# A change to a kernel

A Trainium2 kernel in raw Bass. Each change is traced through the code before it is run; then its result is given, and at the end why.

## The inputs

From the reference program:

~~~python
kernel_name = 'mk_macaron_d1_jaxref_r8_2dbc9f'
~~~

The reference program's inputs, by name, type and shape:

~~~text
L0_attn_q: float32 [2, 512, 512]
L0_attn_w_qkv: float32 [6144, 512]
L0_attn_w_dense: float32 [512, 4096]
L0_ffn_gate_w: float32 [16, 512]
L0_ffn_w_gate_up: float32 [16, 256, 512]
L0_ffn_w_down: float32 [16, 512, 128]
L0_ffn_shared_w_gate_up: float32 [1024, 512]
L0_ffn_shared_w_down: float32 [512, 512]
~~~

## The kernel

This version passes the check below. Parts that the changes do not touch are left out, as marked.

~~~python
from contextlib import ExitStack
from collections import namedtuple
import concourse.bass as bass
from concourse import mybir
F32 = mybir.dt.float32
F32R = mybir.dt.float32r
U32 = mybir.dt.uint32
I32 = mybir.dt.int32
ALU = mybir.AluOpType
ACT = mybir.ActivationFunctionType
AX_X = mybir.AxisListType.X
P = 128
BATCH, SEQ, HID = 2, 512, 512
TOK = BATCH * SEQ
TT = TOK // P
HC = HID // P
NEXP, INTER = 16, 128
NSH = 4
HALF = TT // BATCH
SLOTS = NSH * BATCH
BEFORE = 4
TILES = (2 * TOK + NEXP * (P - 1)) // P
WORDS = TILES // 4 + 1
LOADED_HALF = NEXP // 2 * 16
ROUNDED = 12582912.0
EARLY = (1, 8)
RING = 4
GU = HC * 2 * INTER
FRONT = 2 * INTER
FW = GU + HID
KV, G, D = 8, 4, 128
ST = SEQ // P
SCORE_SCALE = float(D) ** -0.5
MASKED = -1.0e30
EPS = 1e-5
TRI = [P * i * (i + 1) // 2 for i in range(ST + 1)]
COL = [0, 512, 896, 1152]
PARTS = ((0, 0), (0, 1), (1, 0))
def build(nc, x_in, ffn_w, gate_w, wq, wkv, wd, out):
    keep = ExitStack()
    with keep:
        def sb(name, shape, dt, stack=keep):
            return stack.enter_context(nc.sbuf_tensor(name, shape, dt))
        def pair(name, shape, stack=keep):
            return [sb(f"{name}_hi", shape, F32R, stack), sb(f"{name}_lo", shape, F32R, stack)]
        def sem(name):
            return keep.enter_context(nc.semaphore(name))
        def sems(prefix, names):
            return namedtuple("Sems", names)(*[sem(f"{prefix}_{n}") for n in names.split()])
        bank = [keep.enter_context(nc.psum_tensor(f"bank{i}", [P, 512], F32)) for i in range(8)]
        x = sb("x", [P, TT, HID], F32)
        xnT = pair("xnT", [P, HC, TOK])
        ident = sb("ident", [P, P], F32)
        gw_raw = sb("gw_raw", [P, HC, NEXP], F32)
# ... lines 55 to 66 left out
        earlier = sb("earlier", [P, NEXP, NEXP], F32)
# ... lines 68 to 139 left out
        x_rows = nc.dram_tensor("x_rows", [TILES * P, HID], F32).ap()
        y_rows = nc.dram_tensor("y_rows", [TILES * P, HID], F32).ap()
        loaded = sems("loaded", "x0 x1 x2 x3 gate q kv d")
        consts = sems("consts", "mem ident below earlier counts fold zero causal0 causal")
        NORMS = 3
        norm = [sems(f"norm{n}", "var root mul transposed hi lo") for n in range(NORMS)]
# ... lines 146 to 149 left out
        ffn = [sems(f"ffn{n}", "gu_hi gu_lo dn_hi dn_lo g_mm u_mm silu mul act_hi act_lo d_mm added")
               for n in range(2)]
# ... lines 152 to 157 left out
        att = sems("att", "w_hi w_lo proj_mm proj_hi proj_out s_mm masked exp inv normed t_mm t_hi t_lo "
                          "pv_mm pv_hi pv_lo o_mm added")
        stored = sem("stored")
        def wait(eng, s, value):
            if isinstance(value, int) and value <= 0:
                return
            eng.wait_ge(s, value)
        block = keep.enter_context(nc.Block())
        def down_weights(e):
            return wdn_late if e == NSH - 1 else wdn
        def norm_bank(n, t):
            if n == 1:
                return t if t < HALF else 2 * (t % 2)
            return 4 + t % 4
        def copies(n, k, count):
            return 16 * (n * len(range(k, TILES, RING)) + count)
        def places(eng, it, loads=False):
            word = eng.value_load(tile_w[0:1, bass.ds(it, 1)], min_val=0, max_val=NEXP ** (RING + 2) - 1)
            at = [(word >> 4 * k & NEXP - 1) * FW for k in range(RING + 2)]
            if not loads:
                return at, None
            return at, [((word >> 4 * k + 3 & 1) + 1) * LOADED_HALF for k in range(RING + 2)]
        def tile_steps(eng, step, loads=False):
            at, there = places(eng, 0, loads)
            for k in range(4):
                step(0, k, at, there)
            with eng.Fori(1, TILES // 4) as it:
                at, there = places(eng, it, loads)
                for k in range(4):
                    step(it, k, at, there)
            at, there = places(eng, TILES // 4, loads)
            for k in range(TILES % 4 + 1):
                step(TILES // 4, k, at, there)
        def exists(s, first, last):
            return first <= s <= last if isinstance(s, int) else True
        def att_slots(eng, slot):
            for k in range(8):
                slot(0, k)
            with eng.Fori(1, KV - 1) as g:
                for k in range(8):
                    slot(g, k)
            for k in range(8 + 1):
                slot(KV - 1, k)
        def att_tail(slot):
            for k in range(8 + 1, 8 + 5):
                slot(KV - 1, k)
        def o_bank(u):
            return bank[(0, 1, 3, 2)[u - UNITS - 1] if isinstance(u, int) and u > UNITS else 2]
        UNITS = KV * BATCH * G
        PROJ_AHEAD = 4
        QPOS = (0, 1, 3, 5)
        def qpos(u, r, among=QPOS):
            return r if isinstance(u, int) and u >= UNITS - G else among[r]
        XPOS = (None, 2, 4, 6)
        def first_cuts(cut, first=0, last=2 + G):
            flat = "p c d -> p (c d)"
            for n, (w, raw) in enumerate([(wks, raw_kv[:, 0]), (wvs, raw_kv[:, 1])]
                                         + [(wqs[r], raw_q[:, r]) for r in range(G)]):
                if first <= n < last:
                    cut(w[0][:].rearrange(flat), w[1][:].rearrange(flat), raw.rearrange(flat), n + 1)
        def cuts(g, k, cut):
            flat = "p c d -> p (c d)"
            base = 6 + 10 * g
            if k == 4:
                for r in range(G):
                    n = base + 3 + r if exists(8 * g + k, 0, UNITS - 9) else base + 1 + r
                    cut(wds[r][0][:], wds[r][1][:], raw_d[:, r], n)
            if exists(8 * g + k, 0, UNITS - 9):
                if k == 3:
                    cut(wks[0][:].rearrange(flat), wks[1][:].rearrange(flat), raw_kv[:, 0].rearrange(flat), base + 1)
                    cut(wvs[0][:].rearrange(flat), wvs[1][:].rearrange(flat), raw_kv[:, 1].rearrange(flat), base + 2)
                if 4 <= k <= 7:
                    r = k - 4
                    cut(wqs[r][0][:].rearrange(flat), wqs[r][1][:].rearrange(flat), raw_q[:, r].rearrange(flat),
                        base + 7 + r)
        @block.sync
        def _(sp):
            xv = x_in.rearrange("(t p) h -> p t h", p=P)
            for pair_at, s in enumerate((loaded.x0, loaded.x1, loaded.x2, loaded.x3)):
                part = slice(2 * pair_at, 2 * pair_at + 2)
                sp.dma_start(x[:, part, :], xv[:, part, :]).then_inc(s, 16)
            sp.dma_start(gw_raw[:], gate_w).then_inc(loaded.gate, 16)
            def load_shared(n, e):
                f = ffn[n]
                if e >= 2:
                    sp.wait_ge(f.dn_hi, e - 1)
                    sp.wait_ge(f.dn_lo, e - 1)
                sp.dma_start(raw_w[e % 2][:], ffn_w[NEXP + e]).then_inc(raw_loaded[e % 2], 16)
            def load_tile(n, it, k):
                j = 4 * it + k
                wait(sp, moe[n].x_mm, j - RING + 1)
                sp.dma_start(xn[:, k, :], x_rows[bass.ds(j * P, P), :]).then_inc(tile_in[k], 16)
            def store_tile(n, it, k):
                j = 4 * it + k
                sp.wait_ge(moe[n].y_out, j + 1)
                sp.dma_start(y_rows[bass.ds(j * P, P), :], xn[:, RING + k, :]).then_inc(tile_out[k], 16)
            def feed_forward(n):
                if n == 1:
                    sp.wait_ge(att.pv_mm, UNITS)
                for e in range(2):
                    load_shared(n, e)
                if n == 1:
                    sp.wait_ge(att.o_mm, UNITS)
                if n == 0:
                    sp.wait_ge(consts.zero, 1)
                    sp.dma_start(x_rows.rearrange("(j p) h -> p j h", p=P),
                                 experts[:, (NEXP - 1) * FW:(NEXP - 1) * FW + HID].unsqueeze(1).to_broadcast([P, TILES, HID])
                                 ).then_inc(route[n].cleared, 16)
                def load_expert(e):
                    sp.dma_start(experts[:, e * FW:(e + 1) * FW], ffn_w[e]).then_inc(moe[n].weights, 16)
                for e in range(NEXP // 2):
                    if n == 0 and e == 4:
                        load_shared(n, 2)
                    load_expert(e)
                if n == 1:
                    load_shared(n, 2)
                sp.wait_ge(moe[n].weights, LOADED_HALF)
                if n == 0:
                    sp.wait_ge(route[n].cleared, 16)
                for e in range(NEXP // 2, NEXP // 2 + EARLY[n]):
                    load_expert(e)
                sp.wait_ge(route[n].scattered, 2 * TT * 16)
                for k in range(4):
                    load_tile(n, 0, k)
                left = range(NEXP // 2 + EARLY[n], NEXP)
                for e in left[:1]:
                    load_expert(e)
                load_tile(n, 1, 0)
                for e in left[1:3]:
                    load_expert(e)
                load_tile(n, 1, 1)
                for e in left[3:]:
                    load_expert(e)
                for k in range(4):
                    store_tile(n, 0, k)
                    if k < 2:
                        load_tile(n, 1, k + 2)
                with sp.Fori(2, TILES // 4) as it:
                    for k in range(4):
                        load_tile(n, it, k)
                        store_tile(n, it - 1, k)
                last = TILES // 4
                for k in range(4):
                    if k < TILES % 4:
                        load_tile(n, last, k)
                    store_tile(n, last - 1, k)
                for k in range(TILES % 4):
                    if k == TILES % 4 - 2:
                        sp.wait_ge(moe[n].gu_mm, TILES)
                        load_shared(n, 3)
                    store_tile(n, last, k)
            feed_forward(0)
            sp.wait_ge(moe[0].y_mm, TILES)
            sp.dma_start(raw_kv[:], wkv[0]).then_inc(loaded.kv, 16)
            sp.dma_start(raw_q[:], wq[0]).then_inc(loaded.q, 16)
            sp.dma_start(raw_d[:], wd[0]).then_inc(loaded.d, 16)
            with sp.Fori(1, KV) as g:
                wait(sp, att.w_hi, 6 + 10 * (g - 1))
                wait(sp, att.w_lo, 6 + 10 * (g - 1))
                sp.dma_start(raw_kv[:], wkv[bass.ds(g, 1)].rearrange("a p k c d -> (a p) k c d")).then_inc(loaded.kv, 16)
                sp.dma_start(raw_q[:], wq[bass.ds(g, 1)].rearrange("a p r c d -> (a p) r c d")).then_inc(loaded.q, 16)
                wait(sp, att.w_hi, 6 + 10 * (g - 1) + 6)
                wait(sp, att.w_lo, 6 + 10 * (g - 1) + 6)
                sp.dma_start(raw_d[:], wd[bass.ds(g, 1)].rearrange("a p r h -> (a p) r h")).then_inc(loaded.d, 16)
            feed_forward(1)
            for t in range(TT):
                sp.wait_ge(ffn[1].added, HALF * (SLOTS - 2) + t + 1)
                sp.dma_start(out[t * P:(t + 1) * P, :], x[:, t, :]).then_inc(stored, 16)
            sp.wait_ge(stored, TT * 16)
        @block.gpsimd
        def _(pool):
            nc.gpsimd.memset(experts[:, (NEXP - 1) * FW:(NEXP - 1) * FW + HID], 0.0).then_inc(consts.zero, 1)
            nc.gpsimd.memset(ident[:], 0.0).then_inc(consts.mem, 1)
            nc.gpsimd.memset(ones[:], 1.0).then_inc(consts.mem, 1)
            nc.gpsimd.memset(below[:], 1.0).then_inc(consts.mem, 1)
            nc.gpsimd.memset(earlier[:], 1.0).then_inc(consts.mem, 1)
            nc.gpsimd.iota(counts_i[:], pattern=[[1, TILES + 3]], base=0, channel_multiplier=0).then_inc(consts.mem, 1)
            nc.gpsimd.memset(fold[:], 0.0).then_inc(consts.mem, 1)
            pool.wait_ge(consts.mem, 6)
            nc.gpsimd.affine_select(out=ident[:], in_=ident[:], compare_op=ALU.not_equal, fill=1.0, base=0,
                                    pattern=[[-1, P]], channel_multiplier=1).then_inc(consts.ident, 1)
            nc.gpsimd.affine_select(out=below[:], in_=below[:], compare_op=ALU.is_gt, fill=0.0, base=0,
                                    pattern=[[1, P]], channel_multiplier=-1).then_inc(consts.below, 1)
            nc.gpsimd.affine_select(out=earlier[:], in_=earlier[:], compare_op=ALU.is_gt, fill=0.0, base=0,
                                    pattern=[[1, NEXP], [-1, NEXP]], channel_multiplier=0).then_inc(consts.earlier, 1)
            for m in range(2):
                wait(pool, consts.fold, m)
                nc.gpsimd.affine_select(out=fold[:], in_=fold[:], compare_op=ALU.not_equal, fill=1.0, base=-m * NEXP,
                                        pattern=[[-1, NEXP]], channel_multiplier=1).then_inc(consts.fold, 1)
            nc.gpsimd.tensor_copy(counts[:], counts_i[:]).then_inc(consts.counts, 1)
            def low_gu(n, e):
                pool.wait_ge(ffn[n].gu_hi, e + 1)
                nc.gpsimd.tensor_tensor(wgu[1][:].rearrange("p c k i -> p (c k i)"), raw_w[e % 2][:, 0:GU],
                                        wgu[0][:].bitcast(F32).rearrange("p c k i -> p (c k i)"),
                                        ALU.subtract).then_inc(ffn[n].gu_lo, 1)
            def low_dn(n, e):
                pool.wait_ge(ffn[n].dn_hi, e + 1)
                nc.gpsimd.tensor_tensor(wdn[1][:], raw_w[e % 2][:, GU:FW], wdn[0][:].bitcast(F32),
                                        ALU.subtract).then_inc(ffn[n].dn_lo, 1)
            def routed(n):
                base = n * TILES
                def back(par, at, count):
                    pool.wait_ge(tile_part.back_hi, base + count)
                    nc.gpsimd.tensor_tensor(tback[par][1][:], experts[:, bass.ds(at + FRONT, GU - FRONT)],
                                            tback[par][0][:].bitcast(F32),
                                            ALU.subtract).then_inc(tile_part.back_lo, 1)
                def step(it, k, at, there):
                    j, par = 4 * it + k, k % 2
                    if exists(j, 0, TILES - 2):
                        back(1 - par, at[k + 2], j + 2)
                pool.wait_ge(route[n].table, 1)
                back(0, places(pool, 0)[0][1], 1)
                low_dn(n, BEFORE // 2)
                tile_steps(pool, step)
            def feed_forward(n):
                low_gu(n, 0)
                pool.wait_ge(route[n].rows, 1)
                if n == 0:
                    pool.wait_ge(route[n].cleared, 16)
                for t in range(TT):
                    for m in range(2):
                        nc.gpsimd.indirect_dma_start(
                            out=x_rows, out_offset=bass.IndirectOffsetOnAxis(ap=rows[:, t, m:m + 1], axis=0),
                            in_=xn[:, t, :], in_offset=None).then_inc(route[n].scattered, 16)
                routed(n)
                for k in range(RING):
                    pool.wait_ge(tile_out[k], copies(n + 1, k, 0))
                pool.wait_ge(moe[n].y_mm, TILES)
                for t in range(TT):
                    for m in range(2):
                        nc.gpsimd.indirect_dma_start(
                            out=yg[:, t, m, :], out_offset=None, in_=y_rows,
                            in_offset=bass.IndirectOffsetOnAxis(ap=rows[:, t, m:m + 1], axis=0)
                        ).then_inc(gathered[t], 16)
                    if n == 0 and t >= HALF - 1:
                        first_cuts(low_part, t - HALF + 1, t - HALF + 2)
            def slot(g, k):
                u = 8 * g + k
                r = k % 4
                if exists(u, 0, UNITS - 1):
                    for i in (3, 2, 0, 1):
                        if i == 3:
                            wait(pool, att.inv, u + 1)
                        s = sp_[k % 2][:, TRI[i]:TRI[i + 1]]
                        nc.gpsimd.tensor_tensor(s, s, pinv[k % 2][:, i:i + 1].to_broadcast([P, P * (i + 1)]),
                                                ALU.mult).then_inc(att.normed, 1)
                cuts(g, k, low_part)
            def low_part(hi, lo, raw, count):
                wait(pool, att.w_hi, count)
                nc.gpsimd.tensor_tensor(lo, raw, hi.bitcast(F32), ALU.subtract).then_inc(att.w_lo, 1)
            feed_forward(0)
            first_cuts(low_part, HALF + 1)
            nc.gpsimd.memset(causal[:], 0.0).then_inc(consts.causal0, 1)
            pool.wait_ge(consts.causal0, 1)
            nc.gpsimd.affine_select(out=causal[:, 384:512], in_=causal[:, 384:512], compare_op=ALU.is_ge, fill=MASKED,
                                    base=0, pattern=[[-1, P]], channel_multiplier=1).then_inc(consts.causal, 1)
            att_slots(pool, slot)
            feed_forward(1)
        @block.scalar
        def _(act):
            def roots(n, h):
                act.wait_ge(norm[n].var, h + 1)
                part = slice(HALF * h, HALF * h + HALF)
                nc.scalar.activation(root[:, part], rvar[:, part], ACT.Sqrt).then_inc(norm[n].root, 1)
            def turned_norm(n, h):
                for t in range(HALF * h, HALF * h + HALF):
                    act.wait_ge(norm[n].transposed, t + 1)
                    nc.scalar.activation(xnT[0][:, :, t * P:(t + 1) * P],
                                         bank[norm_bank(n, t)][:].rearrange("p (c t) -> p c t", c=HC),
                                         ACT.Copy).then_inc(norm[n].hi, 1)
            def router(n):
                for b in range(BATCH):
                    act.wait_ge(route[n].logits, b + 1)
                    nc.scalar.activation(logT[b], bank[1 + 2 * b][0:2 * NEXP, :],
                                         ACT.Copy).then_inc(route[n].out, 1)
            def weigh(n):
                act.wait_ge(route[n].sub, 1)
                nc.scalar.activation(ratio[:], below_top[:], ACT.Exp).then_inc(route[n].exp, 1)
            def cut_gu(n, e):
                f = ffn[n]
                act.wait_ge(raw_loaded[e % 2], 16 * (n * NSH // 2 + e // 2 + 1))
                wait(act, f.u_mm, 2 * e)
                nc.scalar.activation(wgu[0][:].rearrange("p c k i -> p (c k i)"), raw_w[e % 2][:, 0:GU],
                                     ACT.Copy).then_inc(f.gu_hi, 1)
            def cut_dn(n, e):
                f = ffn[n]
                if e < NSH - 1:
                    wait(act, f.d_mm, 4 * 2 * e)
                nc.scalar.activation(down_weights(e)[0][:], raw_w[e % 2][:, GU:FW], ACT.Copy).then_inc(f.dn_hi, 1)
            def gate(n, s):
                f = ffn[n]
                act.wait_ge(f.g_mm, s + 1)
                wait(act, f.act_lo, s - 1)
                if s == 1:
                    act.wait_ge(route[n].turned, 1)
                nc.scalar.activation(sg[s % 2][:], bank[s % 2][:], ACT.Silu).then_inc(f.silu, 1)
            def high(n, s):
                f = ffn[n]
                act.wait_ge(f.mul, s + 1)
                wait(act, f.d_mm, 4 * (s - 1))
                nc.scalar.activation(ab[s % 2][0][:], sg[s % 2][:], ACT.Copy).then_inc(f.act_hi, 1)
            def shared(n, first, last):
                for s in range(first, last):
                    gate(n, s)
                    if s % 2 and s // 2 + 1 < NSH:
                        cut_gu(n, s // 2 + 1)
                    if s == SLOTS - 3:
                        cut_dn(n, NSH - 1)
                    high(n, s)
                    if s == 2:
                        cut_dn(n, 1)
# ... lines 469 to 471 left out
                def turned(par, count):
                    act.wait_ge(m.x_mm, count)
                    nc.scalar.activation(xT[par][0][:].rearrange("p c t -> p (c t)"), bank[2 + par][:],
                                         ACT.Copy).then_inc(m.x_out, 1)
                def front(at):
                    nc.scalar.activation(tfront[0][:], experts[:, bass.ds(at, FRONT)],
                                         ACT.Copy).then_inc(tile_part.front_hi, 1)
                def back(par, at, there):
                    act.wait_ge(m.weights, there)
                    nc.scalar.activation(tback[par][0][:], experts[:, bass.ds(at + FRONT, GU - FRONT)],
                                         ACT.Copy).then_inc(tile_part.back_hi, 1)
# ... lines 483 to 506 left out
            def high_part(hi, lo, raw, count):
                nc.scalar.activation(hi, raw, ACT.Copy).then_inc(att.w_hi, 1)
            def attention():
                def high_parts(g, k):
                    u = 8 * g + k
                    if k == 3 and exists(u, 0, UNITS - 9):
                        act.wait_ge(loaded.kv, 16 * (g + 2))
                        act.wait_ge(att.proj_mm, PROJ_AHEAD + 7 * (2 * g) + XPOS[2] + 1)
                    if 4 <= k <= 7 and exists(u, 0, UNITS - 9):
                        act.wait_ge(loaded.q, 16 * (g + 2))
                        act.wait_ge(att.proj_mm, PROJ_AHEAD + 7 * (2 * g + (k - 1) // 4) + QPOS[(k - 1) % 4] + 1)
                    if k == 4:
                        act.wait_ge(loaded.d, 16 * (g + 1))
                        wait(act, att.o_mm, u - 4)
                    cuts(g, k, high_part)
                def turned_hi(u, n, lo_col, hi_col, b):
                    act.wait_ge(att.t_mm, 3 * u + n + 1)
                    if n == 0:
                        wait(act, att.pv_mm, u)
                    if n == 2:
                        nc.scalar.activation(pT_last[:], bank[b][:, hi_col - lo_col:hi_col - lo_col + P], ACT.Copy)
                    nc.scalar.activation(pT[0][:, lo_col:hi_col], bank[b][:, 0:hi_col - lo_col],
                                         ACT.Copy).then_inc(att.t_hi, 1)
                def query(src):
                    nc.scalar.activation(q_first[:], src[:, 0:P], ACT.Copy)
                    nc.scalar.activation(qT[0][:, P:], src[:, P:], ACT.Copy).then_inc(att.proj_hi, 1)
                def key(b):
                    nc.scalar.activation(k_first[b][:], bank[0][:, 0:P], ACT.Copy)
                    nc.scalar.activation(kT[b][0][:], bank[0][:], ACT.Copy).then_inc(att.proj_hi, 1)
                def value(b):
                    nc.scalar.activation(v_last[b][:], bank[0][:, 3 * P:], ACT.Copy)
                    nc.scalar.activation(vv[b][0][:, 0:3, :].rearrange("p c d -> p (c d)"), bank[0][:, 0:3 * P],
                                         ACT.Copy).then_inc(att.proj_hi, 1)
# ... lines 540 to 564 left out
                        turned_norm(1, 1)
                    if r in (1, 3) and exists(u, 0, UNITS - 5):
                        act.wait_ge(att.proj_mm, PROJ_AHEAD + 7 * quad + XPOS[r] + 1)
                        if r == 1:
                            key(1 - b)
                        else:
                            value(1 - b)
                    if k < 8:
                        high_parts(g, k)
                turned_norm(1, 0)
                act.wait_ge(att.proj_mm, 1)
                key(0)
                act.wait_ge(att.proj_mm, 3)
                query(bank[4])
                act.wait_ge(att.proj_mm, 4)
                value(0)
                att_slots(act, slot)
            def feed_forward(n):
                roots(2 * n, 0)
                if n == 1:
                    act.wait_ge(att.o_mm, UNITS)
                if n == 0:
                    act.wait_ge(loaded.gate, 16)
                    nc.scalar.activation(gw[:, :, 0, :], gw_raw[:], ACT.Copy).then_inc(route[n].gate_hi, 1)
                cut_gu(n, 0)
                turned_norm(2 * n, 0)
                roots(2 * n, 1)
                cut_dn(n, 0)
                turned_norm(2 * n, 1)
                shared(n, 0, 1)
                router(n)
                shared(n, 1, 2)
                weigh(n)
                shared(n, 2, BEFORE)
                gate(n, BEFORE)
                routed(n)
                high(n, BEFORE)
                shared(n, BEFORE + 1, SLOTS - 2)
                if n == 0:
                    act.wait_ge(loaded.kv, 16)
                    first_cuts(high_part, 0, 2)
                shared(n, SLOTS - 2, SLOTS - 1)
                if n == 0:
                    act.wait_ge(loaded.q, 16)
                    first_cuts(high_part, 2)
                gate(n, SLOTS - 1)
                if n == 0:
                    roots(1, 0)
                high(n, SLOTS - 1)
# ... lines 614 to 617 left out
        def _(dve):
            def statistics(n, h):
# ... lines 620 to 622 left out
                def then(ins):
                    count[0] += 1
                    ins.then_inc(norm_chain, 1)
                    dve.wait_ge(norm_chain, count[0])
                if n == 1:
                    dve.wait_ge(ffn[0].added, HALF * (SLOTS - 1 + h))
                if n == 2:
                    dve.wait_ge(att.added, UNITS - HALF * (1 - h))
                for t in range(HALF * h, HALF * h + HALF):
                    if n == 0 and t % 2 == 0:
                        dve.wait_ge((loaded.x0, loaded.x1, loaded.x2, loaded.x3)[t // 2], 16)
                    nc.vector.bn_stats(stats[:, t, :], x[:, t, :]).then_inc(norm_chain, 1)
                    count[0] += 1
                for t in range(HALF * h, HALF * h + HALF):
                    dve.wait_ge(norm_chain, count[0] - HALF + 1 + t % HALF)
                    nc.vector.bn_aggr(mv[:, t, :], stats[:, t, :]).then_inc(norm_chain, 1)
                count[0] += HALF
                dve.wait_ge(norm_chain, count[0])
                then(nc.vector.tensor_scalar(veps[:, part], mv[:, part, 1], EPS, None, ALU.add))
                nc.vector.reciprocal(rvar[:, part], veps[:, part]).then_inc(s.var, 1)
                return then
            def scaled(n, h, then):
                s = norm[n]
                part = slice(HALF * h, HALF * h + HALF)
                dve.wait_ge(s.root, h + 1)
                then(nc.vector.tensor_tensor(newt[:, part], root[:, part], root[:, part], ALU.mult))
                then(nc.vector.tensor_tensor(newt[:, part], newt[:, part], veps[:, part], ALU.mult))
                then(nc.vector.tensor_scalar(newt[:, part], newt[:, part], -0.5, 1.5, ALU.mult, ALU.add))
                then(nc.vector.tensor_tensor(rstd[:, part], newt[:, part], root[:, part], ALU.mult))
                for t in range(HALF * h, HALF * h + HALF):
                    nc.vector.tensor_scalar(xn[:, t, :], x[:, t, :], mv[:, t, 0:1], rstd[:, t:t + 1], ALU.subtract,
                                            ALU.mult).then_inc(s.mul, 1)
            def normalise(n, h):
                scaled(n, h, statistics(n, h))
            def turned_norm(n, h):
                s = norm[n]
                for t in range(HALF * h, HALF * h + HALF):
                    dve.wait_ge(s.hi, t + 1)
                    nc.vector.tensor_tensor(xnT[1][:, :, t * P:(t + 1) * P],
                                            bank[norm_bank(n, t)][:].rearrange("p (c t) -> p c t", c=HC),
                                            xnT[0][:, :, t * P:(t + 1) * P].bitcast(F32),
                                            ALU.subtract).then_inc(s.lo, 1)
            def router(n):
                s = route[n]
                count = [0]
                def then(ins):
                    count[0] += 1
                    ins.then_inc(s.chain, 1)
                    dve.wait_ge(s.chain, count[0])
                logits = bank[7][:, 0:TT * NEXP].rearrange("p (t e) -> p t e", e=NEXP)
                dve.wait_ge(s.turned, 1)
                then(nc.vector.tensor_copy(scores[:], logits))
                for t in range(TT):
                    last = nc.vector.max(top8[:, t, :], scores[:, t, :])
                then(last)
                for t in range(TT):
                    last = nc.vector.max_index(idx8[:, t, :], top8[:, t, :], scores[:, t, :])
                then(last)
                then(nc.vector.tensor_copy(idxf[:], idx8[:]))
                dve.wait_ge(consts.counts, 1)
                for m in range(2):
                    then(nc.vector.tensor_tensor(hot[:, m], counts[:, 0:NEXP].unsqueeze(1).to_broadcast([P, TT, NEXP]),
                                                 idxf[:, :, m:m + 1].to_broadcast([P, TT, NEXP]), ALU.is_equal))
                nc.vector.tensor_tensor(chosen[:], hot[:, 0], hot[:, 1], ALU.add).then_inc(s.chosen, 1)
                nc.vector.tensor_tensor(below_top[:], top8[:, :, 1], top8[:, :, 0], ALU.subtract).then_inc(s.sub, 1)
                return then
# ... lines 689 to 722 left out
            def low_gu(n, e):
                dve.wait_ge(ffn[n].gu_hi, e + 1)
                nc.vector.tensor_tensor(wgu[1][:].rearrange("p c k i -> p (c k i)"), raw_w[e % 2][:, 0:GU],
                                        wgu[0][:].bitcast(F32).rearrange("p c k i -> p (c k i)"),
                                        ALU.subtract).then_inc(ffn[n].gu_lo, 1)
            def low_dn(n, e):
                dve.wait_ge(ffn[n].dn_hi, e + 1)
                w = down_weights(e)
                nc.vector.tensor_tensor(w[1][:], raw_w[e % 2][:, GU:FW], w[0][:].bitcast(F32),
                                        ALU.subtract).then_inc(ffn[n].dn_lo, 1)
            def add_down(n, s):
                f = ffn[n]
                for t in range(HALF):
                    tile = HALF * (s % 2) + t
                    dve.wait_ge(f.d_mm, HALF * s + t + 1)
                    wait(dve, f.added, HALF * (s - 2) + t + 1)
                    if s >= SLOTS - 2:
                        dve.wait_ge(moe[n].added, 8 * (s % 2) + 4 * (t // 2) + 3 + t % 2)
                    nc.vector.scalar_tensor_tensor(out=x[:, tile, :], in0=bank[4 + t][:], scalar=0.5,
                                                   in1=x[:, tile, :], op0=ALU.mult, op1=ALU.add).then_inc(f.added, 1)
            def multiply(n, s):
                f = ffn[n]
                dve.wait_ge(f.silu, s + 1)
                dve.wait_ge(f.u_mm, s + 1)
                nc.vector.tensor_tensor(sg[s % 2][:], sg[s % 2][:], bank[2 + s % 2][:], ALU.mult).then_inc(f.mul, 1)
            def low(n, s):
                f = ffn[n]
                dve.wait_ge(f.act_hi, s + 1)
                nc.vector.tensor_tensor(ab[s % 2][1][:], sg[s % 2][:], ab[s % 2][0][:].bitcast(F32),
                                        ALU.subtract).then_inc(f.act_lo, 1)
            def shared(n, first, last):
                for s in range(first, last):
                    if s == 1:
                        low_gu(n, 1)
                    multiply(n, s)
                    if s % 2 and s != 1 and s // 2 + 1 < NSH:
                        low_gu(n, s // 2 + 1)
                    low(n, s)
                    if s == SLOTS - 3:
                        low_dn(n, NSH - 1)
                    if s:
                        add_down(n, s - 1)
                    if s == 2:
                        low_dn(n, 1)
# ... lines 767 to 769 left out
                def turned(par, count):
                    dve.wait_ge(m.x_out, count)
                    nc.vector.tensor_tensor(xT[par][1][:].rearrange("p c t -> p (c t)"), bank[2 + par][:],
                                            xT[par][0][:].bitcast(F32).rearrange("p c t -> p (c t)"),
                                            ALU.subtract).then_inc(tile_part.x_lo, 1)
                def front(at, count):
                    dve.wait_ge(tile_part.front_hi, base + count)
                    nc.vector.tensor_tensor(tfront[1][:], experts[:, bass.ds(at, FRONT)],
                                            tfront[0][:].bitcast(F32), ALU.subtract).then_inc(tile_part.front_lo, 1)
# ... lines 779 to 799 left out
            def combine(n, t):
                for m in range(2):
                    for tile in (t, t + 1):
                        if m == 0:
                            dve.wait_ge(gathered[tile], 2 * 16 * (n + 1))
                            dve.wait_ge(ffn[n].added, HALF * (SLOTS - 4) + tile + 1)
                        wait(dve, moe[n].added, 2 * t + 2 * m - 1 + tile - t)
                        nc.vector.scalar_tensor_tensor(out=x[:, tile, :], in0=yg[:, tile, m, :],
                                                       scalar=wtop[:, tile, m:m + 1], in1=x[:, tile, :],
                                                       op0=ALU.mult, op1=ALU.add).then_inc(moe[n].added, 1)
            def attention():
                def turned_lo(u, n, lo_col, hi_col, b):
                    dve.wait_ge(att.t_hi, 3 * u + n + 1)
                    nc.vector.tensor_tensor(pT[1][:, lo_col:hi_col], bank[b][:, 0:hi_col - lo_col],
                                            pT[0][:, lo_col:hi_col].bitcast(F32), ALU.subtract).then_inc(att.t_lo, 1)
                def low(dst, src, hi, s):
                    nc.vector.tensor_tensor(dst, src, hi.bitcast(F32), ALU.subtract).then_inc(s, 1)
                after_statistics = []
                def slot(g, k):
# ... lines 819 to 842 left out
                    if exists(u, 5, UNITS + 4):
                        tile = (3, 4, 5, 6, 7, 0, 1, 2)[k % 8]
                        dve.wait_ge(att.o_mm, u - 4)
                        nc.vector.tensor_tensor(x[:, tile, :], o_bank(u)[:], x[:, tile, :], ALU.add).then_inc(att.added, 1)
                    if exists(u, 1, UNITS):
                        ru, bu = (k - 1) % 4, ((k - 1) // 4) % 2
# ... lines 849 to 854 left out
                    if exists(u, 0, UNITS - 5):
# ... lines 856 to 861 left out
                        if r == 3:
                            dve.wait_ge(att.proj_hi, 3 + 6 * quad + 5 + 1)
                            low(vv[1 - b][1][:, 0:3, :].rearrange("p c d -> p (c d)"), bank[0][:, 0:3 * P],
                                vv[1 - b][0][:, 0:3, :].rearrange("p c d -> p (c d)"), att.proj_out)
                dve.wait_ge(consts.causal, 1)
                dve.wait_ge(att.proj_hi, 1)
                low(kT[0][1][:], bank[0][:], kT[0][0][:], att.proj_out)
                dve.wait_ge(att.proj_mm, 2)
                nc.vector.tensor_copy(vT[:], bank[3][:]).then_inc(att.proj_out, 1)
                dve.wait_ge(att.proj_hi, 2)
                low(qT[1][:, P:], bank[4][:, P:], qT[0][:, P:], att.proj_out)
                dve.wait_ge(att.proj_hi, 3)
                low(vv[0][1][:, 0:3, :].rearrange("p c d -> p (c d)"), bank[0][:, 0:3 * P],
                    vv[0][0][:, 0:3, :].rearrange("p c d -> p (c d)"), att.proj_out)
                att_slots(dve, slot)
                normalise(2, 0)
                att_tail(slot)
            def feed_forward(n):
                if n == 0:
                    normalise(2 * n, 0)
                turned_norm(2 * n, 0)
                if n == 0:
                    dve.wait_ge(route[n].gate_hi, 1)
                    nc.vector.tensor_tensor(gw[:, :, 1, :], gw_raw[:], gw[:, :, 0, :].bitcast(F32),
                                            ALU.subtract).then_inc(route[n].gate_lo, 1)
                normalise(2 * n, 1)
                turned_norm(2 * n, 1)
                low_dn(n, 0)
                shared(n, 0, 1)
                then = router(n)
                place(n, then)
                shared(n, 1, 2)
                tabulate(n, then)
                shared(n, 2, BEFORE)
                multiply(n, BEFORE)
                routed(n)
                low(n, BEFORE)
                shared(n, BEFORE + 1, SLOTS - 1)
                combine(n, 0)
                combine(n, 2)
            feed_forward(0)
            add_down(0, SLOTS - 2)
            then = statistics(1, 0)
            multiply(0, SLOTS - 1)
            scaled(1, 0, then)
            low(0, SLOTS - 1)
            turned_norm(1, 0)
# ... lines 909 to 920 left out
        def _(pe):
            def turn_norm(n, h):
                if n == 0:
                    pe.wait_ge(consts.ident, 1)
                for t in range(HALF * h, HALF * h + HALF):
                    pe.wait_ge(norm[n].mul, t + 1)
                    wait(pe, norm[n].lo, t - 1 if n == 1 and h == 1 else t - 3)
                    for c in range(HC):
                        last = nc.tensor.transpose(bank[norm_bank(n, t)][:, c * P:(c + 1) * P], xn[:, t, c * P:(c + 1) * P],
                                                   ident[:])
                    last.then_inc(norm[n].transposed, 1)
            def router(n):
                if n == 0:
                    pe.wait_ge(route[n].gate_lo, 1)
                    pe.wait_ge(consts.fold, 2)
                for b in range(BATCH):
                    pe.wait_ge(norm[2 * n].lo, HALF * (b + 1))
                    for c in range(HC):
                        nc.tensor.matmul(bank[1 + 2 * b][0:2 * NEXP, :], gw[:, c].rearrange("p a e -> p (a e)"),
                                         xnT[0][:, c, b * SEQ:(b + 1) * SEQ],
                                         start=(c == 0), stop=False, skip_group_check=True)
                        last = nc.tensor.matmul(bank[1 + 2 * b][0:NEXP, :], gw[:, c, 0, :],
                                                xnT[1][:, c, b * SEQ:(b + 1) * SEQ],
                                                start=False, stop=(c == HC - 1), skip_group_check=True)
                    last.then_inc(route[n].logits, 1)
                for t in range(TT):
                    if t % HALF == 0:
                        pe.wait_ge(route[n].out, t // HALF + 1)
                    last = nc.tensor.matmul(bank[7][:, t * NEXP:(t + 1) * NEXP],
                                            logT[t // HALF][:, t % HALF * P:(t % HALF + 1) * P], fold[:],
                                            start=True, stop=True)
                last.then_inc(route[n].turned, 1)
            def gate_up(n, s):
                f, tb, par = ffn[n], s % 2, s % 2
                pe.wait_ge(f.gu_lo, s // 2 + 1)
                pe.wait_ge(norm[2 * n].lo, HALF * (tb + 1))
                wait(pe, f.mul, s - 1)
                for half, done in ((0, f.g_mm), (1, f.u_mm)):
                    if half == 1 and s == 2:
                        pe.wait_ge(route[n].rows, 1)
                    m = 0
                    for c in range(HC):
                        if half == 1 and s == 1 and c == 2:
                            rank(n)
                        for a, b in PARTS:
                            last = nc.tensor.matmul(bank[2 * half + par][:], wgu[a][:, c, half, :],
                                                    xnT[b][:, c, tb * SEQ:(tb + 1) * SEQ],
                                                    start=(m == 0), stop=(m == 3 * HC - 1))
                            m += 1
                    last.then_inc(done, 1)
            def down(n, s, tiles=range(HALF)):
                f = ffn[n]
                w = down_weights(s // 2)
                pe.wait_ge(f.dn_lo, s // 2 + 1)
                pe.wait_ge(f.act_lo, s + 1)
                for t in tiles:
                    wait(pe, f.added, HALF * (s - 1) + t + 1)
                    if s == 0 and t == 3:
                        pe.wait_ge(route[n].chosen, 1)
# ... lines 980 to 983 left out
            def rank(n):
                pe.wait_ge(route[n].chosen, 1)
                pe.wait_ge(consts.earlier, 1)
                pe.wait_ge(ffn[n].mul, 1)
                flat = chosen[:].rearrange("p t e -> p (t e)")
                nc.tensor.matmul(bank[2][:, 0:TT * NEXP], below[:], flat, start=True, stop=False,
                                 skip_group_check=True)
                for t in range(TT):
                    last = nc.tensor.matmul(bank[2][:, (t + 1) * NEXP:(TT + 1) * NEXP], ones[:],
                                            chosen[:, t, :].unsqueeze(1).to_broadcast([P, TT - t, NEXP]),
                                            start=False, stop=(t == TT - 1), skip_group_check=True)
                last.then_inc(route[n].ranked, 1)
            def turn(n, k, it, par, count):
                pe.wait_ge(tile_in[k], copies(n, k, it + 1))
                wait(pe, tile_part.x_lo, n * TILES + count - 2)
                for c in range(HC):
                    last = nc.tensor.transpose(bank[2 + par][:, c * P:(c + 1) * P], xn[:, k, c * P:(c + 1) * P],
                                               ident[:])
                last.then_inc(moe[n].x_mm, 1)
            def routed(n):
                m = moe[n]
                base = n * TILES
                def turn_hidden(j, par):
                    pe.wait_ge(m.mul, j)
                    if isinstance(j, int) and j <= 2:
                        pe.wait_ge(ffn[n].added, HALF * (BEFORE - 1) + j)
                    wait(pe, m.h_out, j - 1)
                    nc.tensor.transpose(bank[4 + 1 - par][:, 0:P], ht[:], ident[:]).then_inc(m.h_mm, 1)
                def step(it, k, at, there):
                    j, par = 4 * it + k, k % 2
# ... lines 1014 to 1044 left out
            def attention():
                def project(w, b, before, into=bank[0]):
                    wait(pe, att.proj_out, before)
                    m = 0
                    for c in range(HC):
                        for a, z in PARTS:
                            last = nc.tensor.matmul(into[:], w[a][:, c, :], xnT[z][:, c, b * SEQ:(b + 1) * SEQ],
                                                    start=(m == 0), stop=(m == 3 * HC - 1))
                            m += 1
                    last.then_inc(att.proj_mm, 1)
                def turn_value(before):
                    wait(pe, att.proj_out, before)
                    for j in range(ST):
                        last = nc.tensor.transpose(bank[0][:, j * P:(j + 1) * P], vT[:, j * P:(j + 1) * P], ident[:])
                    last.then_inc(att.proj_mm, 1)
                def turn(par, j, b, at):
                    for i in range(j, ST):
                        last = nc.tensor.transpose(bank[b][:, at + (i - j) * P:at + (i - j + 1) * P],
                                                   sp_[par][:, TRI[i] + j * P:TRI[i] + (j + 1) * P], ident[:])
                    return last
                def slot(g, k):
# ... lines 1066 to 1099 left out
                    if exists(u, 5, UNITS + 4):
                        ob = (0, 1, 1, 1, 1, 0, 0, 0)[k % 8]
                        tile = (r - 1) % 4
                        if r == 1:
                            pe.wait_ge(att.pv_lo, u - 1)
                        wait(pe, att.added, UNITS - HALF if isinstance(u, int) and u > UNITS else u - 5)
                        m = 0
                        for h in range(G):
                            if k == 5:
                                pe.wait_ge(att.w_lo, 6 + 10 * g + (3 if exists(u, 0, UNITS - 9) else 1) + h)
                            for a, z in PARTS:
                                last = nc.tensor.matmul(o_bank(u)[:], oT[ob][h][a][:, tile * P:(tile + 1) * P],
# ... lines 1112 to 1130 left out
                    if isinstance(u, int) and u == 1:
                        pe.wait_ge(att.proj_out, before + QPOS[1] + 1)
                        turn_norm(1, 1)
                        pe.wait_ge(norm[1].lo, TT)
                    if r and exists(u, 0, UNITS - 5):
                        at = before + XPOS[r]
                        if r == 1:
                            if k == 5:
                                pe.wait_ge(att.w_lo, 6 + 10 * g + 2)
                            project(wks, 1 - b, at)
                        if r == 2:
                            project(wvs, 1 - b, at)
                        if r == 3:
                            turn_value(at)
                pe.wait_ge(norm[1].lo, HALF)
                pe.wait_ge(att.w_lo, 1)
                project(wks, 0, 0)
                pe.wait_ge(att.w_lo, 2)
                project(wvs, 0, 0, bank[3])
                pe.wait_ge(att.w_lo, 3)
                pe.wait_ge(ffn[0].added, HALF * SLOTS)
                project(wqs[0], 0, 0, bank[4])
                turn_value(2)
                att_slots(pe, slot)
                att_tail(slot)
            def feed_forward(n):
                turn_norm(2 * n, 0)
                gate_up(n, 0)
                turn_norm(2 * n, 1)
                router(n)
                gate_up(n, 1)
                down(n, 0)
                for s in range(2, BEFORE):
                    gate_up(n, s)
                    down(n, s - 1)
                gate_up(n, BEFORE)
                pe.wait_ge(route[n].table, 1)
                down(n, BEFORE - 1, range(0, HALF // 2))
                pe.wait_ge(ffn[n].mul, BEFORE + 1)
                turn(n, 0, 0, 0, 1)
                down(n, BEFORE - 1, range(HALF // 2, HALF))
                routed(n)
                gate_up(n, BEFORE + 1)
                pe.wait_ge(moe[n].y_out, TILES)
                down(n, BEFORE)
                gate_up(n, BEFORE + 2)
                down(n, BEFORE + 1)
                if n == 0:
                    down(n, SLOTS - 2)
                    gate_up(n, SLOTS - 1)
                    turn_norm(1, 0)
                else:
                    gate_up(n, SLOTS - 1)
                    down(n, SLOTS - 2)
                down(n, SLOTS - 1)
            feed_forward(0)
            attention()
            feed_forward(1)
def _layout(np, q, w_qkv, w_dense, gate, w_gate_up, w_down, sh_gate_up, sh_down):
    gu = w_gate_up.reshape(NEXP, 2, INTER, HC, P).transpose(0, 4, 3, 1, 2).reshape(NEXP, P, GU)
    sgu = sh_gate_up.reshape(2, NSH, INTER, HC, P).transpose(1, 4, 3, 0, 2).reshape(NSH, P, GU)
    dn = w_down.transpose(0, 2, 1)
    sdn = sh_down.reshape(HID, NSH, INTER).transpose(1, 2, 0)
    ffn_w = np.concatenate([np.concatenate([gu, dn], 2), np.concatenate([sgu, sdn], 2)], 0)
    gate_w = gate.reshape(NEXP, HC, P).transpose(2, 1, 0)
    nq = KV * G * D
    wq = w_qkv[:nq].reshape(KV, G, D, HC, P).transpose(0, 4, 1, 3, 2)
    wkv = w_qkv[nq:].reshape(2, KV, D, HC, P).transpose(1, 4, 0, 3, 2)
    wd = w_dense.reshape(HID, KV, G, D).transpose(1, 3, 2, 0)
    return dict(x=q.reshape(TOK, HID), ffn_w=ffn_w, gate_w=gate_w, wq=wq, wkv=wkv, wd=wd)
def kernel(**inputs):
# ... lines 1202 to 1209 left out
    for name, v in laid.items():
        arrays[f"in_{name}"] = np.ascontiguousarray(v)
        args.append(nc.dram_tensor(f"in_{name}", v.shape, mybir.dt.from_np(v.dtype), kind="ExternalInput").ap())
    out = nc.dram_tensor("out_x", (TOK, HID), F32, kind="ExternalOutput").ap()
# ... lines 1214 to 1217 left out
~~~

## The check

Each version is built for the chip and then run in the instruction-level simulator with its race detector on. The run must end, and the outputs must be finite and agree with the reference within bounds. A version can fail by a data race, a semaphore race, a deadlock, NaN or inf, wrong values, a read of memory that it has not written, or a refusal by the build. The simulator fills memory that was never written with NaN and refuses most reads of bytes that still belong to an earlier tile. The race detector takes semaphore waits and drains, with what follows from them, as order. Queue order serves between TensorE's matmuls and transposes, except in the row-tile case below; on another engine it does not order a compute instruction's write after an earlier compute instruction's read, whatever the distance. It also counts as data races, when nothing orders them, two engines on one PSUM bank and 32-partition quadrant, reads included; two matmuls from different row tiles of one tiling mode into one bank and quadrant; and two Pool instructions in which different Q7 cores both read or both write the same 16 partitions, the cores being counted from each operand's start partition. A wait on an engine's compute instruction covers its earlier compute instructions. Most reads of SBUF or PSUM bytes last written under another tensor's name are refused, padding included.

## Change 1, to the kernel above

~~~diff
--- before.py
+++ after.py
@@ -233,10 +233,10 @@
         @block.sync
         def _(sp):
             xv = x_in.rearrange("(t p) h -> p t h", p=P)
-            for pair_at, s in enumerate((loaded.x0, loaded.x1, loaded.x2, loaded.x3)):
+            def load_x(pair_at):
+                s = (loaded.x0, loaded.x1, loaded.x2, loaded.x3)[pair_at]
                 part = slice(2 * pair_at, 2 * pair_at + 2)
                 sp.dma_start(x[:, part, :], xv[:, part, :]).then_inc(s, 16)
-            sp.dma_start(gw_raw[:], gate_w).then_inc(loaded.gate, 16)
             def load_shared(n, e):
                 f = ffn[n]
                 if e >= 2:
@@ -254,8 +254,15 @@
             def feed_forward(n):
                 if n == 1:
                     sp.wait_ge(att.pv_mm, UNITS)
-                for e in range(2):
-                    load_shared(n, e)
+                if n == 0:
+                    load_x(0)
+                    load_x(1)
+                load_shared(n, 0)
+                if n == 0:
+                    load_x(2)
+                    load_x(3)
+                    sp.dma_start(gw_raw[:], gate_w).then_inc(loaded.gate, 16)
+                load_shared(n, 1)
                 if n == 1:
                     sp.wait_ge(att.o_mm, UNITS)
                 if n == 0:
@@ -370,7 +377,8 @@
                 low_dn(n, BEFORE // 2)
                 tile_steps(pool, step)
             def feed_forward(n):
-                low_gu(n, 0)
+                if n == 1:
+                    low_gu(n, 0)
                 pool.wait_ge(route[n].rows, 1)
                 if n == 0:
                     pool.wait_ge(route[n].cleared, 16)
@@ -583,11 +591,11 @@
                 roots(2 * n, 0)
                 if n == 1:
                     act.wait_ge(att.o_mm, UNITS)
+                cut_gu(n, 0)
+                turned_norm(2 * n, 0)
                 if n == 0:
                     act.wait_ge(loaded.gate, 16)
                     nc.scalar.activation(gw[:, :, 0, :], gw_raw[:], ACT.Copy).then_inc(route[n].gate_hi, 1)
-                cut_gu(n, 0)
-                turned_norm(2 * n, 0)
                 roots(2 * n, 1)
                 cut_dn(n, 0)
                 turned_norm(2 * n, 1)
@@ -881,10 +889,12 @@
                     normalise(2 * n, 0)
                 turned_norm(2 * n, 0)
                 if n == 0:
+                    low_gu(n, 0)
+                normalise(2 * n, 1)
+                if n == 0:
                     dve.wait_ge(route[n].gate_hi, 1)
                     nc.vector.tensor_tensor(gw[:, :, 1, :], gw_raw[:], gw[:, :, 0, :].bitcast(F32),
                                             ALU.subtract).then_inc(route[n].gate_lo, 1)
-                normalise(2 * n, 1)
                 turned_norm(2 * n, 1)
                 low_dn(n, 0)
                 shared(n, 0, 1)
@@ -950,6 +960,24 @@
                                             logT[t // HALF][:, t % HALF * P:(t % HALF + 1) * P], fold[:],
                                             start=True, stop=True)
                 last.then_inc(route[n].turned, 1)
+            def first_gate_up(n):
+                f = ffn[n]
+                for m, (a, b) in enumerate(PARTS):
+                    if m == 0:
+                        pe.wait_ge(f.gu_hi, 1)
+                        pe.wait_ge(norm[2 * n].hi, HALF)
+                    elif m == 1:
+                        pe.wait_ge(norm[2 * n].lo, HALF)
+                    else:
+                        pe.wait_ge(f.gu_lo, 1)
+                    for half, done in ((0, f.g_mm), (1, f.u_mm)):
+                        if n == 1 and m == 0:
+                            pe.wait_ge(att.added, UNITS - 3 + 3 * half)
+                        for c in range(HC):
+                            last = nc.tensor.matmul(bank[2 * half][:], wgu[a][:, c, half, :], xnT[b][:, c, 0:SEQ],
+                                                    start=(m == 0 and c == 0), stop=(m == 2 and c == HC - 1))
+                        if m == 2:
+                            last.then_inc(done, 1)
             def gate_up(n, s):
                 f, tb, par = ffn[n], s % 2, s % 2
                 pe.wait_ge(f.gu_lo, s // 2 + 1)
@@ -1153,9 +1181,17 @@
                 turn_value(2)
                 att_slots(pe, slot)
                 att_tail(slot)
+            def keep_busy(count):
+                for _ in range(count):
+                    nc.tensor.transpose(bank[0][:, 0:P], ident[:], ident[:])
             def feed_forward(n):
+                if n == 0:
+                    pe.wait_ge(consts.ident, 1)
+                    keep_busy(36)
                 turn_norm(2 * n, 0)
-                gate_up(n, 0)
+                if n == 0:
+                    keep_busy(8)
+                first_gate_up(n)
                 turn_norm(2 * n, 1)
                 router(n)
                 gate_up(n, 1)
~~~

### Trace

1. Hunks in order.
- SP: the four x loads become `load_x`; order for n=0 is x0, x1, shared 0, x2, x3, gate, shared 1. Semaphores `loaded.x0..x3`, `loaded.gate`, `raw_loaded`.
- Pool: `low_gu(n, 0)` only for n=1 (`wgu[1]`, `gu_lo`).
- ACT: the `gw` high copy moves behind `cut_gu(n, 0)` and `turned_norm(2n, 0)`.
- DVE: `low_gu(0, 0)` is added after `turned_norm(0, 0)`; the `gw` low part moves behind `normalise(0, 1)`.
- PE: `first_gate_up` writes bank 0 and bank 2, reads `wgu`, `xnT`, waits on `gu_hi`, `norm.hi`, `norm.lo`, `gu_lo`, `att.added`.
- PE: `keep_busy` writes `bank[0][:, 0:P]` from `ident`, 36 and 8 times, n=0 only.

2. SP loads. Each x pair keeps its own semaphore, and `statistics` waits 16 on it at even t. For e=0,1 `load_shared` has no wait, and `cut_gu` waits `raw_loaded[0] >= 16` (n=0) or 48 (n=1). For n=1 the order is unchanged. Every load still has its reader's wait.

3. Deadlock in the n=0 start?
- ACT: roots(0,0) needs `var` 1; cut_gu needs the DMA; turned_norm(0,0) needs `transposed` 1..4; gw needs `loaded.gate`; roots(0,1) needs `var` 2.
- DVE: normalise(0,0); turned_norm needs `hi` 1..4; low_gu needs `gu_hi` 1; normalise(0,1) posts `var` 2, then needs `root` 2; gw low needs `gate_hi` 1.
- ACT's gw copy depends only on a DMA and precedes roots(0,1), so `gate_hi` is 1 before `root` is 2.
- PE: turn_norm(0,0) needs `mul` 1..4; `lo` waits are t-3 <= 0. `first_gate_up` needs `gu_hi` 1, `hi` 4, `lo` 4, `gu_lo` 1, all produced before anything that needs PE's turn_norm(0,1).
No cycle forms.

4. `gu_lo` counts, n=0. All four increments now come from DVE in order e=0,1,2,3, so `gu_lo >= s//2+1` names one instruction. DVE `low_gu(0,0)` reads `raw_w[0]` and `wgu[0]` after `gu_hi` 1, which follows ACT's DMA wait. The overwrite of `raw_w[0]` by `load_shared(0,2)` waits `dn_lo >= 1`, a later DVE instruction, which covers the earlier read. Previously the reader was Pool; now that wait covers it directly.

5. `cut_gu(n,1)` overwrites `wgu[0]` after `u_mm >= 2`. `u_mm` 1 is on the last matmul of `first_gate_up` (m=2, half 1, c=3), after `gu_lo` 1; `u_mm` 2 comes from `gate_up(n,1)`. Both low_gu(n,0) and all PE reads are therefore earlier. `g_mm` 1 is on m=2, half 0, c=3, the last write to bank 0.

6. Does Pool lose order by dropping `low_gu(0,0)`? The removed wait is `gu_hi >= 1`. The next Pool line is `wait_ge(route[0].rows, 1)`, with `cleared` after it; these guard the scatter of `xn` as before. `place` is left out. The earlier Pool constants carry their own semaphores.

7. `keep_busy`. `ident` is read after `consts.ident >= 1`. An fp32 transpose of a 128x128 SBUF tile into PSUM has the same form as the ones in `turn_norm`: SBUF operands, PSUM output, 128 columns within a bank. Both operands being `ident` is two reads. Does another engine touch bank 0 then? `norm_bank(0,t)` = 4+t%4. The first other access is `gate(0,0)` reading `bank[0]` after `g_mm >= 1`, which covers earlier PE instructions. The Trainium skill, "TensorE: Matmul & The Clock Gate", states that matmuls start and end in program order, and all use full 128-row tiles. The later `start=True` matmul covers all 512 columns and overwrites. The semaphore-free transposes have no reader.

8. Interleaved groups. Issue order: m=0 bank 0 (start at c=0), m=0 bank 2 (start at c=0), m=1 bank 0, bank 2, m=2 bank 0 (stop), bank 2 (stop). The Trainium skill, "PSUM — Partial Sum Buffer", states that a first matmul clears written-bits only in its own bank, so the two groups do not disturb each other. Each bank gets 12 matmuls: the same (a,b,c) products as `gate_up(n,0)` with par=0, tb=0, columns 0:512. Only the summation order differs. The flag `skip_group_check` appears in the passing code where groups use differing regions of one bank; here every matmul of a group has the same output. The Trainium skill does not say whether the builder objects to alternating banks.

9. Operand readiness, n=0. m=0 (a=0,b=0): `wgu[0]` by `gu_hi` 1, `xnT[0]` tokens 0..511 by `hi` 4. m=1 (0,1): `xnT[1]` by `lo` 4. m=2 (1,0): `wgu[1]` by `gu_lo` 1. While m=0 runs, DVE reads banks 4..7 and shares SBUF reads of `xnT[0]`, `wgu[0]`: different banks, read with read.

10. n=1: who last uses banks 0 and 2? UNITS=64. DVE adds for u=5..68, so add u leaves `att.added` = u-4. `o_bank(65..68)` = banks 0, 1, 3, 2.
- Half 0, bank 0: waits `added >= 61`, the add at u=65, which reads bank 0.
- Half 1, bank 2: waits `added >= 64`, the add at u=68, which reads bank 2.
These adds sit in DVE's `att_tail`, after `normalise(2,0)` and before `turned_norm(2,0)`. The old code reached them through `lo` 4; m=0 no longer waits on `lo`, and the new waits replace it exactly.

11. Can those waits be met? DVE: normalise(2,0) needs `added >= 60` (u=64, in att_slots), and `root` from ACT's roots(2,0). The tail needs `o_mm` 61..64, issued by PE's att_tail before turn_norm(2,0). All precede `first_gate_up`.

12. Other readers of banks 0 and 2 at n=1. ACT's `key`/`value` reads end at u <= 59; ACT's later increments `gu_hi` and `norm[2].hi` 4 cover them and every other ACT attention read. DVE's `low` on bank 0 precedes add 65, covered by `added` 61. DVE's slot lines 819-842 and 849-861 are left out; `norm[2].mul`, waited in turn_norm(2,0), covers slots up to u=64, and `added` 64 covers the tail up to its last add.

13. n=1 operands. `cut_gu(1,0)` follows `o_mm >= 64` and `raw_loaded[0] >= 48`. Pool's `low_gu(1,0)` waits `ffn[1].gu_hi` 1, and m=2 waits its `gu_lo` 1. `norm[2].hi/lo` and `ffn[1]` are separate semaphores starting from 0. PE reads `xnT[0]` tiles 0..3 while DVE writes `xnT[1]`, a different tensor.

14. `gw`. ACT writes `gw[:,:,0,:]` after `loaded.gate`; DVE reads it after `gate_hi` 1; `router` waits `gate_lo` 1. The chain holds in the new positions.

15. Weighing. No printed line shows a race, cycle or changed value. The riskiest new access is the m=0 matmul into bank 2 at n=1, closed by `pe.wait_ge(att.added, UNITS - 3 + 3 * half)` with value 64; bank 0 is closed by value 61. The remaining doubt is the builder's view of interleaved groups. The version is expected to pass.

Verdict before the run: it passes the check (chance of passing: 85 in 100).

### Result

The version passed the check.

## Why change 1 passed

A near version failed with a data race:

~~~text
PsumBankConflict: PSUM bank conflict (core 0): PE WRITE(bank0) and the earlier DVE READ(bank0) both use PSUM bank 0, partitions 0-31, and nothing orders them: the earlier instruction is DVE instruction #1543 and engine PE is only synchronized with DVE instructions through #1542.
Prior Instruction I-4755 : DVE TensorTensor wait:S[att_o_mm]>=61 out=[dt.float32@x_set+2048:[[4096, 128], [1, 512]]] in=[dt.float32@bank0_set:[[512, 128], [1, 512]], dt.float32@x_set+2048:[[4096, 128], [1, 512]]] op=AluOpType.add  update:S[att_added]++1
[cut]
~~~

From that version to this one:

~~~diff
--- before.py
+++ after.py
@@ -972,4 +972,6 @@
                         pe.wait_ge(f.gu_lo, 1)
                     for half, done in ((0, f.g_mm), (1, f.u_mm)):
+                        if n == 1 and m == 0:
+                            pe.wait_ge(att.added, UNITS - 3 + 3 * half)
                         for c in range(HC):
                             last = nc.tensor.matmul(bank[2 * half][:], wgu[a][:, c, half, :], xnT[b][:, c, 0:SEQ],
~~~

The weakest place is the first matmul group of `first_gate_up` at n=1. In `gate_up`, `pe.wait_ge(norm[2 * n].lo, HALF * (tb + 1))` protected bank 0: DVE posts `lo` in `turned_norm(2, 0)`, after `att_tail`, and by the check's rule a wait on an engine's compute instruction covers its earlier compute instructions. At m=0 the new code, apart from the `att.added` line, waits only on ACT's `gu_hi` and `hi`, which do not cover the DVE tail adds that read `o_bank(u)`.

The line `pe.wait_ge(att.added, UNITS - 3 + 3 * half)` restores the order. The add at slot u waits `o_mm >= u - 4` and leaves `att.added` at u - 4. Slot 65 reads bank 0 and gives 61 = 64 - 3; slot 68 reads bank 2 and gives 64.

Without those two lines the message names a DVE TensorTensor, I-4755, with `wait:S[att_o_mm]>=61`, reading `bank0_set` and incrementing `att_added`: the add at u=65. PE was synchronized only through #1542, one short of #1543. The PE write is likely the `start=True` matmul of half 0; its line is cut. The bank 2 case is not run.

The rule is stated in the Trainium skill, "PSUM — Partial Sum Buffer": two engines on one bank and quadrant at once raise a collision error and can give wrong data, so the wait matters on trn2.

The trace in hindsight. Step 10 decided it: it found that m=0 no longer waits on `lo`, and matched 61 to the bank 0 add at u=65 and 64 to the bank 2 add at u=68; the near version's message names the former. The result settles the doubt of steps 8 and 15: the check accepted two accumulation groups alternating between bank 0 and bank 2. Steps 6 and 12 rested on left-out lines (`place`, parts of DVE's `slot` body); the run found no race there, which settles the checker's view only.

To carry over. When a matmul group is started earlier by replacing a wait on one engine with waits on another, list the last readers of its PSUM bank that the dropped wait covered, and compute the semaphore value of each such read against the new wait.
